# A change to a kernel

A Trainium2 kernel in Tile. Each change is traced through the code before it is run; then its result is given, and at the end why.

## The kernel

This version passes the check below.

~~~python
import math
from contextlib import ExitStack
import concourse.bass as bass
import concourse.tile as tile
from concourse import mybir
from concourse._compat import with_exitstack
F32 = mybir.dt.float32
FPR = mybir.dt.float32r
BF16 = mybir.dt.bfloat16
AF = mybir.ActivationFunctionType
ALU = mybir.AluOpType
PSUM = bass.MemoryType.PSUM
P = 128
EPS = 1e-5
NEG = -1e30
SPIN = 9
@with_exitstack
def perceiver_block_kernel(
    es: ExitStack,
    tc: tile.TileContext,
    x: bass.AP,
    ctx: bass.AP,
    ctxT: bass.AP,
    wqT: bass.AP,
    wkT: bass.AP,
    wvT: bass.AP,
    bq: bass.AP,
    bk: bass.AP,
    bv: bass.AP,
    wkq: bass.AP,
    wkup: bass.AP,
    wvup: bass.AP,
    wqa: bass.AP,
    wkr: bass.AP,
    wo: bass.AP,
    gate: bass.AP,
    wg: bass.AP,
    wu: bass.AP,
    wd: bass.AP,
    consts: bass.AP,
    out: bass.AP,
):
    nc = tc.nc
    NG = ctxT.shape[0]
    cp = es.enter_context(tc.tile_pool(name="cp", bufs=1))
    w8 = es.enter_context(tc.tile_pool(name="w8", bufs=6))
    b2 = es.enter_context(tc.tile_pool(name="b2", bufs=2, space=PSUM))
    b1 = es.enter_context(tc.tile_pool(name="b1", bufs=2, space=PSUM))
    cc = es.enter_context(tc.tile_pool(name="cc", bufs=2, space=PSUM))
    def psum2():
        return b2.tile([P, 1024], F32, tag="b2", name="b2t")
    def psum1():
        return b1.tile([P, 512], F32, tag="b1", name="b1t")
    def psumc():
        return cc.tile([P, 512], F32, tag="cc", name="cct")
    def mm3(ps, pairs, first=True, last=True):
        n = 3 * len(pairs)
        i = 0
        for sh, sl, mh, ml in pairs:
            for w, m in ((sh, mh), (sl, mh), (sh, ml)):
                nc.tensor.matmul(ps, lhsT=w, rhs=m, start=first and i == 0, stop=last and i == n - 1)
                i += 1
    main = ExitStack()
    mp = main.enter_context(tc.tile_pool(name="mp", bufs=1))
    raw = main.enter_context(tc.tile_pool(name="raw", bufs=2))
    spl = main.enter_context(tc.tile_pool(name="spl", bufs=3))
    zp = main.enter_context(tc.tile_pool(name="zp", bufs=2))
    xs = cp.tile([P, 2, 512], F32, name="xs")
    con = cp.tile([P, 768], F32, name="con")
    wk = mp.tile([P, 4, 128], F32, name="wk")
    wq = mp.tile([P, 4, 128], F32, name="wq")
    bqt = cp.tile([P, 1], F32, name="bqt")
    bkt = cp.tile([P, 1], F32, name="bkt")
    bvb = cp.tile([P, 512], F32, name="bvb")
    gw = cp.tile([P, 4, 8], F32, name="gw")
    ctxv = ctx.rearrange("(g p j) d -> g p j d", p=P, j=4)
    RT, RN, ST, SN, KP, K, Z = {}, {}, {}, {}, {}, {}, {}
    def load_t(g, part=None):
        if g < NG:
            if g not in RT:
                RT[g] = raw.tile([P, 4, 512], F32, tag="xT", name="xT")
            c = slice(0, 4) if part is None else slice(part, part + 1)
            nc.sync.dma_start(RT[g][:, c, :], ctxT[g][:, c, :])
    def load_n(g, parts=1):
        if 0 <= g < NG:
            b = raw.tile([P, 4, 512], F32, tag="xN", name="xN")
            for i in range(0, 4, 4 // parts):
                c = slice(i, i + 4 // parts)
                nc.sync.dma_start(b[:, c, :], ctxv[g][:, c, :])
            RN[g] = b
    xv = x.rearrange("(t p) d -> p t d", p=P)
    nc.sync.dma_start(wk[:, 0, :], wkT[:, 0, :])
    load_t(0, 0)
    nc.sync.dma_start(wk[:, 1:4, :], wkT[:, 1:4, :])
    nc.sync.dma_start(xs[:, 0, :], xv[:, 0, :])
    nc.sync.dma_start(xs[:, 1, :], xv[:, 1, :])
    for c in range(1, 4):
        load_t(0, c)
    nc.sync.dma_start(con[:, 0:P], consts[:, 0:P])
    nc.sync.dma_start(wq, wqT)
    nc.sync.dma_start(bkt, bk.rearrange("(p o) -> p o", o=1))
    nc.sync.dma_start(bqt, bq.rearrange("(p o) -> p o", o=1))
    for c in range(4):
        load_t(1, c)
    load_n(0, 2)
    load_t(2)
    load_n(1)
    load_t(3)
    ident = con[:, 0:128]
    tabq = con[:, 128:384]
    tabk = con[:, 384:640]
    cmask = con[:, 640:768]
    mh = cp.tile([P, 1], F32, name="mh")
    nc.gpsimd.memset(mh, -0.5)
    ones = cp.tile([P, 1], F32, name="ones")
    nc.gpsimd.memset(ones, 1.0)
    warm = cp.tile([P, 1], F32, name="warm")
    nc.scalar.activation(warm, ones, AF.Sigmoid)
    idle = mp.tile([P, 512], BF16, tag="stage", name="idle", bufs=2)
    nc.vector.memset(idle, 0.0)
    spin = psum2()
    for _ in range(SPIN):
        nc.tensor.matmul(spin[:, 0:512], lhsT=idle[:, 0:P], rhs=idle, start=True, stop=True)
    zacc = mp.tile([P, 4, 256], F32, name="zacc")
    nc.gpsimd.memset(zacc, 0.0)
    def row_stats(t):
        s6 = cp.tile([P, 6], F32, name="s6", bufs=2)
        mv = cp.tile([P, 2], F32, name="mv", bufs=2)
        rs = cp.tile([P, 1], F32, name="rs", bufs=2)
        nc.vector.bn_stats(s6, xs[:, t, :])
        nc.vector.bn_aggr(mv, s6)
        nc.vector.tensor_scalar_add(rs, mv[:, 1:2], EPS)
        nc.gpsimd.tensor_tensor(rs, rs, mh, ALU.pow)
        return mv, rs
    def normalize(dst, t, mv, rs):
        nc.vector.tensor_scalar(dst, xs[:, t, :], mv[:, 0:1], rs, ALU.subtract, ALU.mult)
    def layer_norm(dst, t):
        normalize(dst, t, *row_stats(t))
    def transposed(src, bank=psum1):
        ps = bank()
        for c in range(4):
            nc.tensor.transpose(ps[:, c * P : (c + 1) * P], src[:, c * P : (c + 1) * P], ident)
        return ps.rearrange("p (c q) -> p c q", c=4)
    def split(h, l, a):
        nc.scalar.copy(h, a)
        nc.vector.tensor_tensor(l, a, h.bitcast(F32), ALU.subtract)
    def half_tiles(nm):
        return [[spl.tile([P, 2, 512], FPR, tag=n + nm, name=n + nm) for n in "hl"] for _ in range(2)]
    def split_t(g, part=None):
        if g < NG:
            a = RT[g]
            if g not in ST:
                ST[g] = half_tiles("T")
            if part is None:
                for i, (h, l) in enumerate(ST[g]):
                    split(h, l, a[:, 2 * i : 2 * i + 2, :])
            else:
                h, l = ST[g][part // 2]
                split(h[:, part % 2, :], l[:, part % 2, :], a[:, part, :])
    def split_n(g, part=None):
        if 0 <= g < NG:
            b = RN[g]
            if g not in SN:
                SN[g] = half_tiles("N")
            for i in range(2) if part is None else (part,):
                h, l = SN[g][i]
                split(h, l, b[:, 2 * i : 2 * i + 2, :])
    def keys_product(g, cs):
        if g not in KP:
            KP[g] = psum1()
        mm3(KP[g], [(wkh[:, c, :], wkl[:, c, :], *(m[:, c % 2, :] for m in ST[g][c // 2])) for c in cs],
            first=cs[0] == 0, last=cs[-1] == 3)
    def keys_out(g):
        ps = KP.pop(g)
        kh = zp.tile([P, 512], FPR, name="kh")
        kl = zp.tile([P, 512], FPR, name="kl")
        nc.scalar.activation(kh, ps, AF.Identity, bias=bkt)
        nc.vector.scalar_tensor_tensor(kl, ps, bkt, kh.bitcast(F32), ALU.add, ALU.subtract)
        K[g] = (kh, kl)
    def keys(g):
        if g < NG:
            keys_product(g, range(4))
            keys_out(g)
    zscale = 1.0 / math.sqrt(128.0)
    def scores_product(g):
        kh, kl = K.pop(g)
        ps = psum2().rearrange("p (j q) -> p j q", j=4)
        for j in range(4):
            s = slice(j * P, (j + 1) * P)
            mm3(ps[:, j, :], [(kh[:, s], kl[:, s], qh, ql)])
        return ps
    def scores_out(g, ps, parts=1):
        zh = zp.tile([P, 4, 256], FPR, name="zh")
        z = zp.tile([P, 4, 256], F32, tag="z", name="z", bufs=1)
        zl = zp.tile([P, 4, 256], FPR, name="zl")
        for i in range(0, 4, 4 // parts):
            c = slice(i, i + 4 // parts)
            nc.scalar.activation(zh[:, c], ps[:, c], AF.Sigmoid, scale=zscale)
            nc.scalar.activation(z[:, c], ps[:, c], AF.Sigmoid, scale=zscale)
            nc.vector.tensor_tensor(zl[:, c], z[:, c], zh.bitcast(F32)[:, c], ALU.subtract)
        nc.gpsimd.tensor_tensor(zacc, zacc, z, ALU.add)
        if g == NG - 1:
            nc.scalar.activation(warm, z[:, 0, 0:1], AF.Exp)
        Z[g] = (zh, zl)
    def scores(g):
        if 0 <= g < NG:
            scores_out(g, scores_product(g))
    def mix(g, qs=(0, 1)):
        zh, zl = Z[g]
        for j in range(4):
            h, l = (m[:, j % 2, :] for m in SN[g][j // 2])
            for q in qs:
                s = slice(q * P, (q + 1) * P)
                mm3(ups[q], [(zh[:, j, s], zl[:, j, s], h, l)],
                    first=g == 0 and j == 0, last=g == NG - 1 and j == 3)
    def weight(pool, shape, src, name, tag=None):
        h = pool.tile(shape, FPR, tag=tag or name + "h", name=name + "h")
        l = pool.tile(shape, FPR, tag=tag or name + "l", name=name + "l")
        cut = shape[1] if len(shape) == 2 else 1024 // shape[2]
        def step(s):
            f = src[:, s]
            a = mp.tile([P, 1024], F32, tag="stage", name="stage", bufs=2)
            n = math.prod(f.shape[1:])
            a = a[:, :n]
            if len(shape) == 3:
                a = a.rearrange("p (c n) -> p c n", n=shape[2])
            nc.sync.dma_start(a, f)
            nc.gpsimd.tensor_copy(h[:, s], a)
            nc.gpsimd.tensor_tensor(l[:, s], a, h.bitcast(F32)[:, s], ALU.subtract)
        return h, l, [lambda i=i: step(slice(i, min(shape[1], i + cut))) for i in range(0, shape[1], cut)]
    wv_h, wv_l, st_wv = weight(w8, [P, 4, 512], wvT, "wv", "w8")
    wqa_h, wqa_l, st_wqa = weight(w8, [P, 4, 512], wqa, "wqa", "w8")
    wo_h, wo_l, st_wo = weight(w8, [P, 4, 512], wo, "wo", "w8")
    wkq_h, wkq_l, st_wkq = weight(cp, [P, 4, 256], wkq, "wkq")
    kup_h, kup_l, st_kup = weight(cp, [P, 512], wkup, "kup")
    vup_h, vup_l, st_vup = weight(cp, [P, 512], wvup, "vup")
    wkr_h, wkr_l, st_wkr = weight(cp, [P, 128], wkr, "wkr")
    side = []
    for st in (st_wv, st_wkq, st_kup, st_vup, st_wkr, st_wqa, st_wo):
        side += st
    side.append(lambda: nc.sync.dma_start(bvb, bv.partition_broadcast(P)))
    side.append(lambda: nc.sync.dma_start(gw, gate))
    side.append(lambda: nc.sync.dma_start(con[:, P:], consts[:, P:]))
    ordered = ExitStack()
    ordered.enter_context(tc.manual_schedule())
    wkh = mp.tile([P, 4, 128], FPR, name="wkh")
    wkl = mp.tile([P, 4, 128], FPR, name="wkl")
    xn = zp.tile([P, 2, 512], F32, tag="z", name="xn", bufs=1)
    xnT = zp.tile([P, 4, 256], F32, tag="zh", name="xnT")
    split(wkh[:, 0, :], wkl[:, 0, :], wk[:, 0, :])
    split_t(0, 0)
    keys_product(0, (0,))
    split(wkh[:, 1:4, :], wkl[:, 1:4, :], wk[:, 1:4, :])
    st = [row_stats(t) for t in range(2)]
    split_t(0, 1)
    keys_product(0, (1,))
    for t in range(2):
        normalize(xn[:, t, :], t, *st[t])
    pt = [transposed(xn[:, t, :], psumc) for t in range(2)]
    split_t(0, 2)
    split_t(0, 3)
    for t in range(2):
        nc.scalar.copy(xnT[:, :, t * P : (t + 1) * P], pt[t])
    keys_product(0, (2, 3))
    qps = psumc()[:, :256]
    for c in range(4):
        nc.tensor.matmul(qps, lhsT=wq[:, c, :], rhs=xnT[:, c, :], start=c == 0, stop=c == 3)
    split_t(1, 0)
    keys_out(0)
    split_t(1, 1)
    qh = mp.tile([P, 256], FPR, name="qh")
    ql = mp.tile([P, 256], FPR, name="ql")
    nc.scalar.activation(qh, qps, AF.Identity, bias=bqt)
    nc.vector.scalar_tensor_tensor(ql, qps, bqt, qh.bitcast(F32), ALU.add, ALU.subtract)
    keys_product(1, (0, 1))
    split_t(1, 2)
    split_t(1, 3)
    ps = scores_product(0)
    split_n(0, 0)
    scores_out(0, ps, 2)
    keys_product(1, (2, 3))
    keys_out(1)
    split_n(0, 1)
    ups = [psumc() for _ in range(2)]
    split_t(2)
    mix(0)
    for i in range(2, NG + 1):
        if i > 2:
            load_t(i + 1)
        load_n(i)
        split_t(i + 1)
        keys(i)
        scores(i - 1)
        split_n(i - 1)
        if 2 < i < NG:
            mix(i - 2)
        if i >= 6:
            for _ in range(-(-len(side) // max(1, NG - 2 - i))):
                if side:
                    side.pop(0)()
    assert not side
    ordered.close()
    us = zp.tile([P, 2, 512], F32, tag="z", name="us", bufs=1)
    uh = mp.tile([P, 4, 256], FPR, tag="stage", name="uh", bufs=2)
    ul = mp.tile([P, 4, 256], FPR, tag="stage", name="ul", bufs=2)
    def split_psum(h, l, ps):
        nc.scalar.copy(h, ps)
        nc.vector.tensor_tensor(l, ps, h.bitcast(F32), ALU.subtract)
    def rows(t):
        return slice(t * P, (t + 1) * P)
    def turn_u(t):
        split_psum(uh[:, :, rows(t)], ul[:, :, rows(t)], transposed(us[:, t, :]))
    def add_rows(t, lhs_h, lhs_l, w_h, w_l):
        ps = psumc()
        mm3(ps, [(lhs_h[:, c, rows(t)], lhs_l[:, c, rows(t)], w_h[:, c, :], w_l[:, c, :]) for c in range(4)])
        nc.vector.tensor_tensor(xs[:, t, :], ps, xs[:, t, :], ALU.add)
    mix(NG - 2, (0,))
    mix(NG - 1, (0,))
    nc.scalar.copy(us[:, 0, :], ups[0])
    zrow = zp.tile([P, 256], F32, tag="kh", name="zrow")
    nc.vector.reduce_sum(zrow, zacc.rearrange("p j q -> p q j"), axis=mybir.AxisListType.X)
    mix(NG - 2, (1,))
    turn_u(0)
    zps = psum2()
    zsum = cp.tile([P, 2], F32, name="zsum")
    for t in range(2):
        nc.tensor.matmul(zps[:, t : t + 1], lhsT=zrow[:, rows(t)], rhs=ones, start=True, stop=True)
    nc.vector.tensor_copy(zsum, zps[:, 0:2])
    mix(NG - 1, (1,))
    nc.scalar.copy(us[:, 1, :], ups[1])
    for t in range(2):
        nc.vector.scalar_tensor_tensor(xs[:, t, :], bvb, zsum[:, t : t + 1], xs[:, t, :], ALU.mult, ALU.add)
    add_rows(0, uh, ul, wv_h, wv_l)
    turn_u(1)
    add_rows(1, uh, ul, wv_h, wv_l)
    main.close()
    fp = es.enter_context(tc.tile_pool(name="fp", bufs=1))
    wg_h = fp.tile([P, 4, 1024], FPR, name="wgh")
    wg_l = fp.tile([P, 4, 1024], FPR, name="wgl")
    wu_f = [w8.tile([P, 2, 1024], F32, tag="w8", name=f"wuf{k}") for k in range(2)]
    nxh = [fp.tile([P, 4, P], FPR, name=f"nxh{t}") for t in range(2)]
    nxl = [fp.tile([P, 4, P], FPR, name=f"nxl{t}") for t in range(2)]
    def normed(t):
        xn = aq.tile([P, 512], F32, tag="xn", name="fxn")
        layer_norm(xn, t)
        split_psum(nxh[t], nxl[t], transposed(xn))
    at = ExitStack()
    ap = at.enter_context(tc.tile_pool(name="ap", bufs=1))
    aq = at.enter_context(tc.tile_pool(name="aq", bufs=2))
    kd = [[ap.tile([P, 4, 256], FPR, name=f"kd{n}{c}") for c in range(4)] for n in "hl"]
    zero = ap.tile([P, 1, 1], F32, name="zero")
    nc.vector.memset(zero, 0.0)
    def clear(c):
        for n in range(2):
            (nc.vector.tensor_copy, nc.scalar.copy)[n](kd[n][c], zero.to_broadcast([P, 4, 256]))
    stage = []
    def wg_load(c):
        a = aq.tile([P, 1024], F32, tag="e", name="wgs")
        nc.sync.dma_start(a, wg[:, c, :])
        stage.append(a)
    def wg_split(c):
        a = stage[c]
        nc.scalar.copy(wg_h[:, c, :], a)
        for i in range(2):
            s = slice(i * 512, (i + 1) * 512)
            nc.gpsimd.tensor_tensor(wg_l[:, c, s], a[:, s], wg_h.bitcast(F32)[:, c, s], ALU.subtract)
    wg_load(0)
    wg_load(1)
    clear(0)
    nat = [ap.tile([P, 768], F32, tag=f"nat{t}", name=f"nat{t}") for t in range(2)]
    qth = ap.tile([P, 4, 256], FPR, name="qth")
    qtl = ap.tile([P, 4, 256], FPR, name="qtl")
    cqh = ap.tile([P, 2, 256], FPR, name="cqh")
    cql = ap.tile([P, 2, 256], FPR, name="cql")
    def project(t):
        xn = aq.tile([P, 512], F32, tag="xn", name="xn")
        xh = aq.tile([P, 4, P], FPR, tag="xh", name="xh")
        xl = aq.tile([P, 4, P], FPR, tag="xl", name="xl")
        layer_norm(xn, t)
        split_psum(xh, xl, transposed(xn))
        ps = psum2()
        mm3(ps[:, 512:768], [(xh[:, c, :], xl[:, c, :], wkq_h[:, c, :], wkq_l[:, c, :]) for c in range(4)])
        mm3(ps[:, 0:512], [(xh[:, c, :], xl[:, c, :], wqa_h[:, c, :], wqa_l[:, c, :]) for c in range(4)])
        nc.scalar.copy(nat[t][:, 512:640], ps[:, 512:640])
        nc.vector.tensor_tensor(nat[t][:, 640:768], ps[:, 640:768], tabq[:, rows(t)], ALU.mult)
        nc.scalar.copy(nat[t][:, 0:512], ps[:, 0:512])
    def turn_q(t):
        ps = psum1()[:, :256]
        for c in range(2):
            nc.tensor.transpose(ps[:, rows(c)], nat[t][:, 512 + c * P : 512 + (c + 1) * P], ident)
        split_psum(cqh[:, :, rows(t)], cql[:, :, rows(t)], ps.rearrange("p (c q) -> p c q", c=2))
        split_psum(qth[:, :, rows(t)], qtl[:, :, rows(t)], transposed(nat[t]))
    ckh, ckl = cqh[:, 0, :], cql[:, 0, :]
    qrh, qrl = cqh[:, 1, :], cql[:, 1, :]
    v = ap.tile([P, 2, 512], F32, name="v")
    def values(t):
        ps = psumc()
        mm3(ps, [(ckh[:, rows(t)], ckl[:, rows(t)], vup_h, vup_l)])
        nc.scalar.copy(v[:, t, :], ps)
    def k_chunk(c):
        ps = psumc()[:, :256]
        s = slice(c * P, (c + 1) * P)
        mm3(ps, [(kup_h[:, s], kup_l[:, s], ckh, ckl)])
        kh, kl = kd[0][c], kd[1][c]
        parts = [slice(32 * j, 32 * (j + 1)) for j in range(4)]
        for j, r in enumerate(parts):
            nc.scalar.copy(kh[r, j, :], ps[r, :])
        for j, r in enumerate(parts):
            nc.vector.tensor_tensor(kl[r, j, :], ps[r, :], kh.bitcast(F32)[r, j, :], ALU.subtract)
    project(0)
    wg_split(0)
    wg_load(2)
    clear(1)
    turn_q(0)
    project(1)
    values(0)
    turn_q(1)
    clear(2)
    k_chunk(0)
    ps = psum1()[:, :256]
    mm3(ps, [(wkr_h, wkr_l, ckh, ckl)])
    krf = aq.tile([P, 256], F32, tag="rb", name="krf")
    krh = ap.tile([P, 256], FPR, name="krh")
    krl = ap.tile([P, 256], FPR, name="krl")
    nc.vector.tensor_tensor(krf, ps, tabk, ALU.mult)
    nc.scalar.copy(krh, krf)
    nc.vector.tensor_tensor(krl, krf, krh.bitcast(F32), ALU.subtract)
    k_chunk(1)
    clear(3)
    rm = ap.tile([P, 2, 256], F32, name="rm")
    ps = psum2()
    for t in range(2):
        mm3(ps[:, t * 256 : (t + 1) * 256], [(qrh[:, rows(t)], qrl[:, rows(t)], krh, krl)])
    nc.vector.tensor_tensor(rm[:, 0, 0:P], ps[:, 0:P], cmask, ALU.add)
    nc.vector.tensor_tensor(rm[:, 1, P : 2 * P], ps[:, 256 + P : 512], cmask, ALU.add)
    nc.vector.tensor_copy(rm[:, 1, 0:P], ps[:, 256 : 256 + P])
    values(1)
    for c in range(2, 4):
        k_chunk(c)
    ath = ap.tile([P, 4, 256], FPR, tag="nat0", name="ath")
    atl = ap.tile([P, 4, 256], FPR, tag="nat1", name="atl")
    def attn_scores(c, t):
        w = (t + 1) * P
        s = slice(t * P, (t + 1) * P)
        ps = psum2()
        pv = ps[:, : 4 * w].rearrange("p (h k) -> p h k", h=4)
        kh, kl = kd[0][c], kd[1][c]
        for b in range(t + 1):
            hs = slice(0, 4) if t == 0 else slice(2 * b, 2 * b + 2)
            mm3(pv[:, hs, :], [(qth[:, c, s], qtl[:, c, s], kh[:, hs, :w], kl[:, hs, :w])])
        e = aq.tile([P, 4, 256], F32, tag="e", name="e")
        nb = aq.tile([P, 4], F32, name="nb", bufs=3)
        sums = aq.tile([P, 4], F32, name="sums", bufs=3)
        ri = aq.tile([P, 128], F32, name="ri")
        for h in range(4):
            nc.vector.tensor_tensor_reduce(e[:, h, :w], pv[:, h, :], rm[:, t, :w], -0.125, 3e38, ALU.add, ALU.min, nb[:, h : h + 1])
        for h in range(4):
            nc.scalar.activation(e[:, h, :w], e[:, h, :w], AF.Exp, bias=nb[:, h : h + 1], scale=-1.0,
                                 accum_out=sums[:, h : h + 1])
        nc.vector.reciprocal(sums, sums)
        nc.gpsimd.tensor_copy(ri.rearrange("p (h d) -> p h d", h=4), sums.unsqueeze(2).to_broadcast([P, 4, 32]))
        return e, ri
    def attn_T(c, t, e, ri):
        pt = aq.tile([P, 2, 4, 128], F32, name="pt")
        for b in range(t + 1):
            ps = psum1()
            for h in range(4):
                nc.tensor.transpose(ps[:, h * P : (h + 1) * P], e[:, h, b * P : (b + 1) * P], ident)
            eng = nc.vector.tensor_copy if b == 0 else nc.scalar.copy
            eng(pt[:, b], ps.rearrange("p (h q) -> p h q", h=4))
        return pt
    def attn_out(c, t, pt, ri):
        s = slice(t * P, (t + 1) * P)
        ps = psumc()
        for b in range(t + 1):
            for h in range(4):
                r = slice(32 * h, 32 * (h + 1))
                n = slice((4 * c + h) * 32, (4 * c + h + 1) * 32)
                nc.tensor.matmul(ps[r, 0:P], lhsT=v[:, b, n], rhs=pt[:, b, h, :], start=b == 0, stop=b == t)
        nc.tensor.matmul(ps[:, P : 2 * P], lhsT=ri, rhs=ident, start=True, stop=True)
        rb = aq.tile([P, P], F32, tag="rb", name="rb")
        at = aq.tile([P, P], F32, name="at")
        nc.scalar.copy(rb, ps[:, P : 2 * P])
        nc.vector.tensor_tensor(at, ps[:, 0:P], rb, ALU.mult)
        nc.scalar.copy(ath[:, c, s], at)
        nc.vector.tensor_tensor(atl[:, c, s], at, ath.bitcast(F32)[:, c, s], ALU.subtract)
    units = [(0, 0), (1, 0), (0, 1), (2, 0), (1, 1), (3, 0), (2, 1), (3, 1)]
    done, turned = {}, {}
    for i in range(len(units) + 2):
        if i < len(units):
            done[i] = attn_scores(*units[i])
        if 1 <= i <= len(units):
            e, ri = done.pop(i - 1)
            turned[i - 1] = attn_T(*units[i - 1], e, ri), ri
        if i >= 2:
            attn_out(*units[i - 2], *turned.pop(i - 2))
            if units[i - 2] == (3, 0):
                add_rows(0, ath, atl, wo_h, wo_l)
                normed(0)
        if i < 4:
            if i > 0:
                wg_split(i)
            if i == 1:
                wg_load(3)
            if i == 2:
                for k in range(2):
                    nc.sync.dma_start(wu_f[k], wu[:, 2 * k : 2 * k + 2, :])
    add_rows(1, ath, atl, wo_h, wo_l)
    normed(1)
    at.close()
    ff = es.enter_context(tc.tile_pool(name="ff", bufs=1))
    fq = es.enter_context(tc.tile_pool(name="fq", bufs=2))
    wu_h = ff.tile([P, 4, 1024], FPR, name="wuh")
    wu_l = ff.tile([P, 4, 1024], FPR, name="wul")
    wd_h = [w8.tile([P, 4, 512], FPR, tag="w8", name=f"wd{i}h") for i in range(2)]
    wd_l = [w8.tile([P, 4, 512], FPR, tag="w8", name=f"wd{i}l") for i in range(2)]
    def split_w(h, l, a):
        nc.scalar.copy(h, a)
        nc.gpsimd.tensor_tensor(l, a, h.bitcast(F32), ALU.subtract)
    hot = [ff.tile([P, 8], F32, name=f"hot{t}") for t in range(2)]
    rank = ff.tile([P, 8], F32, name="rank")
    nc.gpsimd.iota(rank, pattern=[[-1, 8]], base=8, channel_multiplier=0, allow_small_or_imprecise_dtypes=True)
    def route(t):
        ps = psumc()
        n = 0
        for c in range(4):
            for a in (nxh[t], nxl[t]):
                nc.tensor.matmul(ps[:, 0:8], lhsT=a.bitcast(F32)[:, c, :], rhs=gw[:, c, :], start=n == 0, stop=n == 7)
                n += 1
        top = fq.tile([P, 1], F32, name="top")
        cand = fq.tile([P, 8], F32, name="cand")
        best = fq.tile([P, 1], F32, name="best")
        nc.vector.reduce_max(top, ps[:, 0:8], axis=mybir.AxisListType.X)
        nc.vector.scalar_tensor_tensor(cand, ps[:, 0:8], top, rank, ALU.is_ge, ALU.mult)
        nc.vector.reduce_max(best, cand, axis=mybir.AxisListType.X)
        nc.vector.tensor_scalar(hot[t], rank, best, None, ALU.is_equal)
    def gate_up(t, i):
        ps = psum2()
        s = slice(i * 512, (i + 1) * 512)
        for k, (wh, wl) in enumerate(((wg_h, wg_l), (wu_h, wu_l))):
            mm3(ps[:, k * 512 : (k + 1) * 512], [(nxh[t][:, c, :], nxl[t][:, c, :], wh[:, c, s], wl[:, c, s]) for c in range(4)])
        return ps
    def inter(t, i, ps):
        r = fq.tile([P, 512], F32, name="r")
        f = fq.tile([P, 512], F32, name="f")
        for e in range(4):
            b = slice(e * P, (e + 1) * P)
            nc.scalar.activation(r[:, b], ps[:, b], AF.Relu, scale=hot[t][:, 4 * i + e : 4 * i + e + 1])
        nc.vector.tensor_tensor(f, ps[:, 512:1024], r, ALU.mult)
        nc.vector.tensor_tensor(f, f, r, ALU.mult)
        return f
    ith = [[fq.tile([P, 4, P], FPR, name=f"ith{i}") for i in range(2)] for t in range(2)]
    itl = [[fq.tile([P, 4, P], FPR, name=f"itl{i}") for i in range(2)] for t in range(2)]
    def turn(t, i, f):
        split_psum(ith[t][i], itl[t][i], transposed(f))
    ys = [psumc() for _ in range(2)]
    def down(t, i):
        mm3(ys[t], [(ith[t][i][:, e, :], itl[t][i][:, e, :], wd_h[i][:, e, :], wd_l[i][:, e, :]) for e in range(4)],
            first=i == 0, last=i == 1)
    def finish(t):
        o = fq.tile([P, 512], F32, name="o")
        nc.vector.tensor_tensor(o, ys[t], xs[:, t, :], ALU.add)
        nc.sync.dma_start(out[t * P : (t + 1) * P, :], o)
    for c in range(4):
        split_w(wu_h[:, c, :], wu_l[:, c, :], wu_f[c // 2][:, c % 2, :])
    p00 = gate_up(0, 0)
    route(0)
    f00 = inter(0, 0, p00)
    p01 = gate_up(0, 1)
    route(1)
    f01 = inter(0, 1, p01)
    turn(0, 0, f00)
    for k in range(4):
        a = fq.tile([P, 2, 512], F32, name="wds")
        nc.sync.dma_start(a, wd[:, 2 * k : 2 * k + 2, :])
        s = slice(2 * (k % 2), 2 * (k % 2) + 2)
        split_w(wd_h[k // 2][:, s, :], wd_l[k // 2][:, s, :], a)
    f10 = inter(1, 0, gate_up(1, 0))
    turn(0, 1, f01)
    f11 = inter(1, 1, gate_up(1, 1))
    down(0, 0)
    turn(1, 0, f10)
    down(0, 1)
    finish(0)
    down(1, 0)
    turn(1, 1, f11)
    down(1, 1)
    finish(1)
def layout(inputs):
    import numpy as np
    def arr(n):
        return np.asarray(inputs[n])
    def cols(a):
        d, n = a.shape
        return a.reshape(d // P, P, n).transpose(1, 0, 2)
    x = arr("x")
    ctx = arr("ctx_1024")
    T, D = x.shape[1:]
    S = ctx.shape[1]
    half = 16
    swap = np.r_[half : 2 * half, 0:half]
    wqr = arr("L0_attn_W_q_rope")
    wkr = arr("L0_attn_W_k_rope")
    wg = arr("L0_ffn_wg")
    wu = arr("L0_ffn_wu")
    E = wg.shape[0]
    inv = np.float32(1.0) / np.float32(10000.0) ** (np.arange(0, 32, 2, dtype=np.float32) / np.float32(32))
    fr = np.outer(np.arange(T, dtype=np.float32), inv)
    cos, sin = np.cos(fr).T, np.sin(fr).T
    c = np.concatenate([cos, cos])
    s = np.concatenate([-sin, sin])
    consts = np.zeros((P, 768), np.float32)
    consts[:, 0:128] = np.eye(P)
    consts[:, 128:384] = np.concatenate([c, s, c, s]).T.reshape(2, P, P).transpose(1, 0, 2).reshape(P, 256)
    consts[:, 384:640] = np.concatenate([c, s, s, c])
    consts[:, 640:768] = np.triu(np.full((P, P), NEG, np.float32), 1)
    d = {
        "x": x[0],
        "ctx": ctx[0],
        "ctxT": ctx[0].reshape(S // 512, P, 4, D // P, P).transpose(0, 4, 3, 2, 1).reshape(S // 512, P, D // P, 512),
        "wqT": cols(arr("L0_xattn_Wq").T),
        "wkT": cols(arr("L0_xattn_Wk").T),
        "wvT": cols(arr("L0_xattn_Wv").T),
        "bq": arr("L0_xattn_bq"),
        "bk": arr("L0_xattn_bk"),
        "bv": arr("L0_xattn_bv"),
        "wkq": cols(np.concatenate([arr("L0_attn_W_kv_down"), wqr, wqr[:, swap], wqr, wqr[:, swap]], axis=1)),
        "wkup": arr("L0_attn_W_k_up"),
        "wvup": arr("L0_attn_W_v_up"),
        "wqa": cols(arr("L0_attn_W_q")),
        "wkr": np.concatenate([wkr, wkr[:, swap], wkr[:, swap], wkr], axis=1),
        "wo": cols(arr("L0_attn_W_o")),
        "gate": cols(arr("L0_ffn_gate_w").T),
        "wg": cols(wg.transpose(1, 0, 2).reshape(D, E * P)),
        "wu": cols(wu.transpose(1, 0, 2).reshape(D, E * P)),
        "wd": arr("L0_ffn_wd").transpose(1, 0, 2),
        "consts": consts,
    }
    return {k: np.ascontiguousarray(a) for k, a in d.items()}
def kernel(**inputs):
    import numpy as _np
    import concourse.bacc as _bacc
    from concourse.bass_utils import run_bass_kernel_spmd as _run
    nc = _bacc.Bacc("TRN2", target_bir_lowering=False, num_devices=1)
    data = layout(inputs)
    arrays, args = {}, []
    for name, a in data.items():
        arrays[f"in_{name}_dram"] = a
        args.append(nc.dram_tensor(f"in_{name}_dram", a.shape, mybir.dt.from_np(a.dtype), kind="ExternalInput").ap())
    shape = inputs["x"].shape
    args.append(nc.dram_tensor("out_0_dram", tuple(shape[1:]), F32, kind="ExternalOutput").ap())
    with tile.TileContext(nc, schedule_with_timeline_sim=True) as tc:
        perceiver_block_kernel(tc, *args)
    r = _run(nc, [arrays], core_ids=[0])
    return _np.asarray(r.results[0]["out_0_dram"]).reshape(shape)
~~~

## The check

Each version is built for the chip and then run in the instruction-level simulator with its race detector on. The run must end, and the outputs must be finite and agree with the reference within bounds. A version can fail by a data race, a semaphore race, a deadlock, NaN or inf, wrong values, a read of memory that it has not written, or a refusal by the build. The simulator fills memory that was never written with NaN and refuses most reads of bytes that still belong to an earlier tile. Tile gives a tile its slot at its first write; tiles of one tag take their slots in the order in which the code first writes them, while other ready work may be reordered; a deadlock over slots is found when the kernel is built.

## Change 1, to the kernel above

~~~diff
--- before.py
+++ after.py
@@ -60,6 +60,13 @@
             for w, m in ((sh, mh), (sl, mh), (sh, ml)):
                 nc.tensor.matmul(ps, lhsT=w, rhs=m, start=first and i == 0, stop=last and i == n - 1)
                 i += 1
+    def mm_hi(ps, pairs):
+        for i, (sh, sl, mh, ml) in enumerate(pairs):
+            nc.tensor.matmul(ps, lhsT=sh, rhs=mh, start=i == 0, stop=False)
+            nc.tensor.matmul(ps, lhsT=sh, rhs=ml, start=False, stop=False)
+    def mm_lo(ps, pairs):
+        for i, (sh, sl, mh, ml) in enumerate(pairs):
+            nc.tensor.matmul(ps, lhsT=sl, rhs=mh, start=False, stop=i == len(pairs) - 1)
     main = ExitStack()
     mp = main.enter_context(tc.tile_pool(name="mp", bufs=1))
     raw = main.enter_context(tc.tile_pool(name="raw", bufs=2))
@@ -299,40 +306,42 @@
                 if side:
                     side.pop(0)()
     assert not side
-    ordered.close()
     us = zp.tile([P, 2, 512], F32, tag="z", name="us", bufs=1)
     uh = mp.tile([P, 4, 256], FPR, tag="stage", name="uh", bufs=2)
     ul = mp.tile([P, 4, 256], FPR, tag="stage", name="ul", bufs=2)
-    def split_psum(h, l, ps):
+    def rows(t):
+        return slice(t * P, (t + 1) * P)
+    def hi_lo(h, l, ps):
         nc.scalar.copy(h, ps)
         nc.vector.tensor_tensor(l, ps, h.bitcast(F32), ALU.subtract)
-    def rows(t):
-        return slice(t * P, (t + 1) * P)
-    def turn_u(t):
-        split_psum(uh[:, :, rows(t)], ul[:, :, rows(t)], transposed(us[:, t, :]))
-    def add_rows(t, lhs_h, lhs_l, w_h, w_l):
-        ps = psumc()
-        mm3(ps, [(lhs_h[:, c, rows(t)], lhs_l[:, c, rows(t)], w_h[:, c, :], w_l[:, c, :]) for c in range(4)])
+    def product(t, lhs_h, lhs_l, w_h, w_l, cs, ps):
+        mm3(ps, [(lhs_h[:, c, rows(t)], lhs_l[:, c, rows(t)], w_h[:, c, :], w_l[:, c, :]) for c in cs],
+            first=cs[0] == 0, last=cs[-1] == 3)
+    def add_rows(t, ps):
         nc.vector.tensor_tensor(xs[:, t, :], ps, xs[:, t, :], ALU.add)
     mix(NG - 2, (0,))
     mix(NG - 1, (0,))
-    nc.scalar.copy(us[:, 0, :], ups[0])
     zrow = zp.tile([P, 256], F32, tag="kh", name="zrow")
     nc.vector.reduce_sum(zrow, zacc.rearrange("p j q -> p q j"), axis=mybir.AxisListType.X)
+    nc.scalar.copy(us[:, 0, :], ups[0])
     mix(NG - 2, (1,))
-    turn_u(0)
+    hi_lo(uh[:, :, rows(0)], ul[:, :, rows(0)], transposed(us[:, 0, :]))
     zps = psum2()
     zsum = cp.tile([P, 2], F32, name="zsum")
     for t in range(2):
         nc.tensor.matmul(zps[:, t : t + 1], lhsT=zrow[:, rows(t)], rhs=ones, start=True, stop=True)
     nc.vector.tensor_copy(zsum, zps[:, 0:2])
+    for t in range(2):
+        nc.vector.scalar_tensor_tensor(xs[:, t, :], bvb, zsum[:, t : t + 1], xs[:, t, :], ALU.mult, ALU.add)
     mix(NG - 1, (1,))
     nc.scalar.copy(us[:, 1, :], ups[1])
-    for t in range(2):
-        nc.vector.scalar_tensor_tensor(xs[:, t, :], bvb, zsum[:, t : t + 1], xs[:, t, :], ALU.mult, ALU.add)
-    add_rows(0, uh, ul, wv_h, wv_l)
-    turn_u(1)
-    add_rows(1, uh, ul, wv_h, wv_l)
+    x1 = [psumc() for _ in range(2)]
+    product(0, uh, ul, wv_h, wv_l, (0, 1), x1[0])
+    ut = transposed(us[:, 1, :])
+    product(0, uh, ul, wv_h, wv_l, (2, 3), x1[0])
+    hi_lo(uh[:, :, rows(1)], ul[:, :, rows(1)], ut)
+    product(1, uh, ul, wv_h, wv_l, range(4), x1[1])
+    add_rows(0, x1[0])
     main.close()
     fp = es.enter_context(tc.tile_pool(name="fp", bufs=1))
     wg_h = fp.tile([P, 4, 1024], FPR, name="wgh")
@@ -340,172 +349,221 @@
     wu_f = [w8.tile([P, 2, 1024], F32, tag="w8", name=f"wuf{k}") for k in range(2)]
     nxh = [fp.tile([P, 4, P], FPR, name=f"nxh{t}") for t in range(2)]
     nxl = [fp.tile([P, 4, P], FPR, name=f"nxl{t}") for t in range(2)]
-    def normed(t):
-        xn = aq.tile([P, 512], F32, tag="xn", name="fxn")
-        layer_norm(xn, t)
-        split_psum(nxh[t], nxl[t], transposed(xn))
     at = ExitStack()
     ap = at.enter_context(tc.tile_pool(name="ap", bufs=1))
     aq = at.enter_context(tc.tile_pool(name="aq", bufs=2))
     kd = [[ap.tile([P, 4, 256], FPR, name=f"kd{n}{c}") for c in range(4)] for n in "hl"]
     zero = ap.tile([P, 1, 1], F32, name="zero")
     nc.vector.memset(zero, 0.0)
-    def clear(c):
-        for n in range(2):
-            (nc.vector.tensor_copy, nc.scalar.copy)[n](kd[n][c], zero.to_broadcast([P, 4, 256]))
+    def clear(n, c, eng):
+        eng(kd[n][c], zero.to_broadcast([P, 4, 256]))
     stage = []
     def wg_load(c):
         a = aq.tile([P, 1024], F32, tag="e", name="wgs")
         nc.sync.dma_start(a, wg[:, c, :])
         stage.append(a)
-    def wg_split(c):
-        a = stage[c]
-        nc.scalar.copy(wg_h[:, c, :], a)
+    def wg_hi(c):
+        nc.scalar.copy(wg_h[:, c, :], stage[c])
+    def wg_lo(c):
         for i in range(2):
             s = slice(i * 512, (i + 1) * 512)
-            nc.gpsimd.tensor_tensor(wg_l[:, c, s], a[:, s], wg_h.bitcast(F32)[:, c, s], ALU.subtract)
+            nc.gpsimd.tensor_tensor(wg_l[:, c, s], stage[c][:, s], wg_h.bitcast(F32)[:, c, s], ALU.subtract)
     wg_load(0)
     wg_load(1)
-    clear(0)
     nat = [ap.tile([P, 768], F32, tag=f"nat{t}", name=f"nat{t}") for t in range(2)]
     qth = ap.tile([P, 4, 256], FPR, name="qth")
     qtl = ap.tile([P, 4, 256], FPR, name="qtl")
     cqh = ap.tile([P, 2, 256], FPR, name="cqh")
     cql = ap.tile([P, 2, 256], FPR, name="cql")
-    def project(t):
-        xn = aq.tile([P, 512], F32, tag="xn", name="xn")
-        xh = aq.tile([P, 4, P], FPR, tag="xh", name="xh")
-        xl = aq.tile([P, 4, P], FPR, tag="xl", name="xl")
-        layer_norm(xn, t)
-        split_psum(xh, xl, transposed(xn))
-        ps = psum2()
-        mm3(ps[:, 512:768], [(xh[:, c, :], xl[:, c, :], wkq_h[:, c, :], wkq_l[:, c, :]) for c in range(4)])
-        mm3(ps[:, 0:512], [(xh[:, c, :], xl[:, c, :], wqa_h[:, c, :], wqa_l[:, c, :]) for c in range(4)])
+    v = ap.tile([P, 2, 512], F32, name="v")
+    xn = [aq.tile([P, 512], F32, tag="xn", name="xn") for _ in range(2)]
+    xh = [aq.tile([P, 4, P], FPR, tag="xh", name="xh") for _ in range(2)]
+    xl = [aq.tile([P, 4, P], FPR, tag="xl", name="xl") for _ in range(2)]
+    ckh, ckl = cqh[:, 0, :], cql[:, 0, :]
+    qrh, qrl = cqh[:, 1, :], cql[:, 1, :]
+    def terms(t, w_h, w_l):
+        return [(xh[t][:, c, :], xl[t][:, c, :], w_h[:, c, :], w_l[:, c, :]) for c in range(4)]
+    def natural(t, ps):
         nc.scalar.copy(nat[t][:, 512:640], ps[:, 512:640])
         nc.vector.tensor_tensor(nat[t][:, 640:768], ps[:, 640:768], tabq[:, rows(t)], ALU.mult)
         nc.scalar.copy(nat[t][:, 0:512], ps[:, 0:512])
-    def turn_q(t):
+    def turn_ck(t):
         ps = psum1()[:, :256]
         for c in range(2):
             nc.tensor.transpose(ps[:, rows(c)], nat[t][:, 512 + c * P : 512 + (c + 1) * P], ident)
-        split_psum(cqh[:, :, rows(t)], cql[:, :, rows(t)], ps.rearrange("p (c q) -> p c q", c=2))
-        split_psum(qth[:, :, rows(t)], qtl[:, :, rows(t)], transposed(nat[t]))
-    ckh, ckl = cqh[:, 0, :], cql[:, 0, :]
-    qrh, qrl = cqh[:, 1, :], cql[:, 1, :]
-    v = ap.tile([P, 2, 512], F32, name="v")
+        return ps.rearrange("p (c q) -> p c q", c=2)
     def values(t):
         ps = psumc()
         mm3(ps, [(ckh[:, rows(t)], ckl[:, rows(t)], vup_h, vup_l)])
-        nc.scalar.copy(v[:, t, :], ps)
+        return ps
+    s0 = row_stats(0)
+    for c in range(2):
+        clear(0, c, nc.scalar.copy)
+        clear(1, c, nc.scalar.copy)
+    normalize(xn[0], 0, *s0)
+    pt0 = transposed(xn[0])
+    nc.scalar.copy(xh[0], pt0)
+    add_rows(1, x1[1])
+    s1 = row_stats(1)
+    nc.vector.tensor_tensor(xl[0], pt0, xh[0].bitcast(F32), ALU.subtract)
+    wg_hi(0)
+    wg_hi(1)
+    pq0 = psum2()
+    tk, tq = terms(0, wkq_h, wkq_l), terms(0, wqa_h, wqa_l)
+    mm_hi(pq0[:, 512:768], tk)
+    mm_hi(pq0[:, 0:512], tq)
+    normalize(xn[1], 1, *s1)
+    wg_lo(0)
+    wg_lo(1)
+    wg_load(2)
+    wg_load(3)
+    pt1 = transposed(xn[1])
+    mm_lo(pq0[:, 512:768], tk)
+    mm_lo(pq0[:, 0:512], tq)
+    hi_lo(xh[1], xl[1], pt1)
+    natural(0, pq0)
+    clear(0, 2, nc.vector.tensor_copy)
+    pq1 = psum2()
+    tk, tq = terms(1, wkq_h, wkq_l), terms(1, wqa_h, wqa_l)
+    mm_hi(pq1[:, 512:768], tk)
+    mm_hi(pq1[:, 0:512], tq)
+    tc0 = turn_ck(0)
+    tq0 = transposed(nat[0])
+    mm_lo(pq1[:, 512:768], tk)
+    mm_lo(pq1[:, 0:512], tq)
+    hi_lo(cqh[:, :, rows(0)], cql[:, :, rows(0)], tc0)
+    hi_lo(qth[:, :, rows(0)], qtl[:, :, rows(0)], tq0)
+    natural(1, pq1)
+    v0 = values(0)
+    tc1 = turn_ck(1)
+    tq1 = transposed(nat[1])
+    hi_lo(cqh[:, :, rows(1)], cql[:, :, rows(1)], tc1)
+    pr = psumc()[:, :256]
+    mm3(pr, [(wkr_h, wkr_l, ckh, ckl)])
+    krf = aq.tile([P, 256], F32, tag="rb", name="krf")
+    krh = ap.tile([P, 256], FPR, name="krh")
+    krl = ap.tile([P, 256], FPR, name="krl")
+    nc.vector.tensor_tensor(krf, pr, tabk, ALU.mult)
+    nc.scalar.copy(krh, krf)
+    nc.vector.tensor_tensor(krl, krf, krh.bitcast(F32), ALU.subtract)
+    pk = psum2().rearrange("p (c k) -> p c k", c=4)
     def k_chunk(c):
-        ps = psumc()[:, :256]
         s = slice(c * P, (c + 1) * P)
-        mm3(ps, [(kup_h[:, s], kup_l[:, s], ckh, ckl)])
+        mm3(pk[:, c, :], [(kup_h[:, s], kup_l[:, s], ckh, ckl)])
+    def k_blocks(c):
         kh, kl = kd[0][c], kd[1][c]
         parts = [slice(32 * j, 32 * (j + 1)) for j in range(4)]
         for j, r in enumerate(parts):
-            nc.scalar.copy(kh[r, j, :], ps[r, :])
+            nc.scalar.copy(kh[r, j, :], pk[r, c, :])
         for j, r in enumerate(parts):
-            nc.vector.tensor_tensor(kl[r, j, :], ps[r, :], kh.bitcast(F32)[r, j, :], ALU.subtract)
-    project(0)
-    wg_split(0)
-    wg_load(2)
-    clear(1)
-    turn_q(0)
-    project(1)
-    values(0)
-    turn_q(1)
-    clear(2)
+            nc.vector.tensor_tensor(kl[r, j, :], pk[r, c, :], kh.bitcast(F32)[r, j, :], ALU.subtract)
     k_chunk(0)
-    ps = psum1()[:, :256]
-    mm3(ps, [(wkr_h, wkr_l, ckh, ckl)])
-    krf = aq.tile([P, 256], F32, tag="rb", name="krf")
-    krh = ap.tile([P, 256], FPR, name="krh")
-    krl = ap.tile([P, 256], FPR, name="krl")
-    nc.vector.tensor_tensor(krf, ps, tabk, ALU.mult)
-    nc.scalar.copy(krh, krf)
-    nc.vector.tensor_tensor(krl, krf, krh.bitcast(F32), ALU.subtract)
     k_chunk(1)
-    clear(3)
+    k_blocks(0)
     rm = ap.tile([P, 2, 256], F32, name="rm")
-    ps = psum2()
+    ps = psum1()
     for t in range(2):
         mm3(ps[:, t * 256 : (t + 1) * 256], [(qrh[:, rows(t)], qrl[:, rows(t)], krh, krl)])
     nc.vector.tensor_tensor(rm[:, 0, 0:P], ps[:, 0:P], cmask, ALU.add)
     nc.vector.tensor_tensor(rm[:, 1, P : 2 * P], ps[:, 256 + P : 512], cmask, ALU.add)
     nc.vector.tensor_copy(rm[:, 1, 0:P], ps[:, 256 : 256 + P])
-    values(1)
-    for c in range(2, 4):
-        k_chunk(c)
+    k_chunk(2)
+    k_chunk(3)
+    k_blocks(1)
+    hi_lo(qth[:, :, rows(1)], qtl[:, :, rows(1)], tq1)
+    nc.scalar.copy(v[:, 0, :], v0)
+    clear(1, 2, nc.scalar.copy)
+    clear(0, 3, nc.vector.tensor_copy)
+    clear(1, 3, nc.scalar.copy)
+    k_blocks(2)
+    k_blocks(3)
+    v1 = values(1)
+    nc.scalar.copy(v[:, 1, :], v1)
+    wg_hi(2)
+    wg_hi(3)
+    wg_lo(2)
+    wg_lo(3)
+    for k in range(2):
+        nc.sync.dma_start(wu_f[k], wu[:, 2 * k : 2 * k + 2, :])
     ath = ap.tile([P, 4, 256], FPR, tag="nat0", name="ath")
     atl = ap.tile([P, 4, 256], FPR, tag="nat1", name="atl")
-    def attn_scores(c, t):
-        w = (t + 1) * P
-        s = slice(t * P, (t + 1) * P)
-        ps = psum2()
-        pv = ps[:, : 4 * w].rearrange("p (h k) -> p h k", h=4)
-        kh, kl = kd[0][c], kd[1][c]
-        for b in range(t + 1):
-            hs = slice(0, 4) if t == 0 else slice(2 * b, 2 * b + 2)
-            mm3(pv[:, hs, :], [(qth[:, c, s], qtl[:, c, s], kh[:, hs, :w], kl[:, hs, :w])])
-        e = aq.tile([P, 4, 256], F32, tag="e", name="e")
-        nb = aq.tile([P, 4], F32, name="nb", bufs=3)
-        sums = aq.tile([P, 4], F32, name="sums", bufs=3)
-        ri = aq.tile([P, 128], F32, name="ri")
-        for h in range(4):
-            nc.vector.tensor_tensor_reduce(e[:, h, :w], pv[:, h, :], rm[:, t, :w], -0.125, 3e38, ALU.add, ALU.min, nb[:, h : h + 1])
-        for h in range(4):
-            nc.scalar.activation(e[:, h, :w], e[:, h, :w], AF.Exp, bias=nb[:, h : h + 1], scale=-1.0,
-                                 accum_out=sums[:, h : h + 1])
-        nc.vector.reciprocal(sums, sums)
-        nc.gpsimd.tensor_copy(ri.rearrange("p (h d) -> p h d", h=4), sums.unsqueeze(2).to_broadcast([P, 4, 32]))
-        return e, ri
-    def attn_T(c, t, e, ri):
-        pt = aq.tile([P, 2, 4, 128], F32, name="pt")
-        for b in range(t + 1):
-            ps = psum1()
+    class Unit:
+        def __init__(self, c, t):
+            self.c, self.t, self.w = c, t, (t + 1) * P
+        def scores(self):
+            c, t, w = self.c, self.t, self.w
+            ps = psum2()
+            pv = ps[:, : 4 * w].rearrange("p (h k) -> p h k", h=4)
+            kh, kl = kd[0][c], kd[1][c]
+            for b in range(t + 1):
+                hs = slice(0, 4) if t == 0 else slice(2 * b, 2 * b + 2)
+                mm3(pv[:, hs, :], [(qth[:, c, rows(t)], qtl[:, c, rows(t)], kh[:, hs, :w], kl[:, hs, :w])])
+            self.e = aq.tile([P, 4, 256], F32, tag="e", name="e")
+            self.nb = aq.tile([P, 4], F32, name="nb", bufs=3)
             for h in range(4):
-                nc.tensor.transpose(ps[:, h * P : (h + 1) * P], e[:, h, b * P : (b + 1) * P], ident)
-            eng = nc.vector.tensor_copy if b == 0 else nc.scalar.copy
-            eng(pt[:, b], ps.rearrange("p (h q) -> p h q", h=4))
-        return pt
-    def attn_out(c, t, pt, ri):
-        s = slice(t * P, (t + 1) * P)
-        ps = psumc()
-        for b in range(t + 1):
+                nc.vector.tensor_tensor_reduce(self.e[:, h, :w], pv[:, h, :], rm[:, t, :w], -0.125, 3e38,
+                                               ALU.add, ALU.min, self.nb[:, h : h + 1])
+        def exp(self):
+            e, w = self.e, self.w
+            self.sums = aq.tile([P, 4], F32, name="sums", bufs=3)
             for h in range(4):
-                r = slice(32 * h, 32 * (h + 1))
-                n = slice((4 * c + h) * 32, (4 * c + h + 1) * 32)
-                nc.tensor.matmul(ps[r, 0:P], lhsT=v[:, b, n], rhs=pt[:, b, h, :], start=b == 0, stop=b == t)
-        nc.tensor.matmul(ps[:, P : 2 * P], lhsT=ri, rhs=ident, start=True, stop=True)
-        rb = aq.tile([P, P], F32, tag="rb", name="rb")
-        at = aq.tile([P, P], F32, name="at")
-        nc.scalar.copy(rb, ps[:, P : 2 * P])
-        nc.vector.tensor_tensor(at, ps[:, 0:P], rb, ALU.mult)
-        nc.scalar.copy(ath[:, c, s], at)
-        nc.vector.tensor_tensor(atl[:, c, s], at, ath.bitcast(F32)[:, c, s], ALU.subtract)
-    units = [(0, 0), (1, 0), (0, 1), (2, 0), (1, 1), (3, 0), (2, 1), (3, 1)]
-    done, turned = {}, {}
-    for i in range(len(units) + 2):
-        if i < len(units):
-            done[i] = attn_scores(*units[i])
-        if 1 <= i <= len(units):
-            e, ri = done.pop(i - 1)
-            turned[i - 1] = attn_T(*units[i - 1], e, ri), ri
+                nc.scalar.activation(e[:, h, :w], e[:, h, :w], AF.Exp, bias=self.nb[:, h : h + 1], scale=-1.0,
+                                     accum_out=self.sums[:, h : h + 1])
+        def invert(self):
+            self.ri = aq.tile([P, 128], F32, name="ri")
+            nc.vector.reciprocal(self.sums, self.sums)
+            nc.gpsimd.tensor_copy(self.ri.rearrange("p (h d) -> p h d", h=4),
+                                  self.sums.unsqueeze(2).to_broadcast([P, 4, 32]))
+        def turn(self):
+            self.pt = aq.tile([P, 2, 4, 128], F32, name="pt")
+            for b in range(self.t + 1):
+                ps = psum1()
+                for h in range(4):
+                    nc.tensor.transpose(ps[:, h * P : (h + 1) * P], self.e[:, h, b * P : (b + 1) * P], ident)
+                eng = nc.vector.tensor_copy if b == 0 else nc.scalar.copy
+                eng(self.pt[:, b], ps.rearrange("p (h q) -> p h q", h=4))
+        def mixed(self):
+            c, t = self.c, self.t
+            ps = psumc()
+            for b in range(t + 1):
+                for h in range(4):
+                    r = slice(32 * h, 32 * (h + 1))
+                    n = slice((4 * c + h) * 32, (4 * c + h + 1) * 32)
+                    nc.tensor.matmul(ps[r, 0:P], lhsT=v[:, b, n], rhs=self.pt[:, b, h, :], start=b == 0, stop=b == t)
+            nc.tensor.matmul(ps[:, P : 2 * P], lhsT=self.ri, rhs=ident, start=True, stop=True)
+            rb = aq.tile([P, P], F32, tag="rb", name="rb")
+            at = aq.tile([P, P], F32, name="at")
+            nc.scalar.copy(rb, ps[:, P : 2 * P])
+            nc.vector.tensor_tensor(at, ps[:, 0:P], rb, ALU.mult)
+            nc.scalar.copy(ath[:, c, rows(t)], at)
+            nc.vector.tensor_tensor(atl[:, c, rows(t)], at, ath.bitcast(F32)[:, c, rows(t)], ALU.subtract)
+    def normed(t):
+        xn = aq.tile([P, 512], F32, tag="xn", name="fxn")
+        layer_norm(xn, t)
+        hi_lo(nxh[t], nxl[t], transposed(xn))
+    units = [Unit(c, t) for c, t in ((0, 0), (1, 0), (0, 1), (2, 0), (1, 1), (3, 0), (2, 1), (3, 1))]
+    n = len(units)
+    units[0].scores()
+    for i in range(n + 2):
+        if 1 <= i <= n:
+            units[i - 1].turn()
+        if i + 1 < n:
+            units[i + 1].scores()
+        if i < n:
+            units[i].exp()
+        if 1 <= i <= n:
+            units[i - 1].invert()
         if i >= 2:
-            attn_out(*units[i - 2], *turned.pop(i - 2))
-            if units[i - 2] == (3, 0):
-                add_rows(0, ath, atl, wo_h, wo_l)
+            u = units[i - 2]
+            u.mixed()
+            if (u.c, u.t) == (3, 0):
+                x2 = psumc()
+                product(0, ath, atl, wo_h, wo_l, range(4), x2)
+                add_rows(0, x2)
                 normed(0)
-        if i < 4:
-            if i > 0:
-                wg_split(i)
-            if i == 1:
-                wg_load(3)
-            if i == 2:
-                for k in range(2):
-                    nc.sync.dma_start(wu_f[k], wu[:, 2 * k : 2 * k + 2, :])
-    add_rows(1, ath, atl, wo_h, wo_l)
+    x2 = psumc()
+    product(1, ath, atl, wo_h, wo_l, range(4), x2)
+    add_rows(1, x2)
     normed(1)
     at.close()
     ff = es.enter_context(tc.tile_pool(name="ff", bufs=1))
@@ -514,9 +572,9 @@
     wu_l = ff.tile([P, 4, 1024], FPR, name="wul")
     wd_h = [w8.tile([P, 4, 512], FPR, tag="w8", name=f"wd{i}h") for i in range(2)]
     wd_l = [w8.tile([P, 4, 512], FPR, tag="w8", name=f"wd{i}l") for i in range(2)]
-    def split_w(h, l, a):
+    def split_w(h, l, a, eng):
         nc.scalar.copy(h, a)
-        nc.gpsimd.tensor_tensor(l, a, h.bitcast(F32), ALU.subtract)
+        eng.tensor_tensor(l, a, h.bitcast(F32), ALU.subtract)
     hot = [ff.tile([P, 8], F32, name=f"hot{t}") for t in range(2)]
     rank = ff.tile([P, 8], F32, name="rank")
     nc.gpsimd.iota(rank, pattern=[[-1, 8]], base=8, channel_multiplier=0, allow_small_or_imprecise_dtypes=True)
@@ -534,12 +592,10 @@
         nc.vector.scalar_tensor_tensor(cand, ps[:, 0:8], top, rank, ALU.is_ge, ALU.mult)
         nc.vector.reduce_max(best, cand, axis=mybir.AxisListType.X)
         nc.vector.tensor_scalar(hot[t], rank, best, None, ALU.is_equal)
-    def gate_up(t, i):
-        ps = psum2()
+    def expand(t, i, ps, k):
+        wh, wl = ((wg_h, wg_l), (wu_h, wu_l))[k]
         s = slice(i * 512, (i + 1) * 512)
-        for k, (wh, wl) in enumerate(((wg_h, wg_l), (wu_h, wu_l))):
-            mm3(ps[:, k * 512 : (k + 1) * 512], [(nxh[t][:, c, :], nxl[t][:, c, :], wh[:, c, s], wl[:, c, s]) for c in range(4)])
-        return ps
+        mm3(ps[:, k * 512 : (k + 1) * 512], [(nxh[t][:, c, :], nxl[t][:, c, :], wh[:, c, s], wl[:, c, s]) for c in range(4)])
     def inter(t, i, ps):
         r = fq.tile([P, 512], F32, name="r")
         f = fq.tile([P, 512], F32, name="f")
@@ -552,40 +608,61 @@
     ith = [[fq.tile([P, 4, P], FPR, name=f"ith{i}") for i in range(2)] for t in range(2)]
     itl = [[fq.tile([P, 4, P], FPR, name=f"itl{i}") for i in range(2)] for t in range(2)]
     def turn(t, i, f):
-        split_psum(ith[t][i], itl[t][i], transposed(f))
-    ys = [psumc() for _ in range(2)]
+        hi_lo(ith[t][i], itl[t][i], transposed(f))
     def down(t, i):
         mm3(ys[t], [(ith[t][i][:, e, :], itl[t][i][:, e, :], wd_h[i][:, e, :], wd_l[i][:, e, :]) for e in range(4)],
             first=i == 0, last=i == 1)
     def finish(t):
         o = fq.tile([P, 512], F32, name="o")
         nc.vector.tensor_tensor(o, ys[t], xs[:, t, :], ALU.add)
-        nc.sync.dma_start(out[t * P : (t + 1) * P, :], o)
-    for c in range(4):
-        split_w(wu_h[:, c, :], wu_l[:, c, :], wu_f[c // 2][:, c % 2, :])
-    p00 = gate_up(0, 0)
-    route(0)
-    f00 = inter(0, 0, p00)
-    p01 = gate_up(0, 1)
-    route(1)
-    f01 = inter(0, 1, p01)
-    turn(0, 0, f00)
-    for k in range(4):
+        nc.sync.dma_start(out[rows(t), :], o)
+    wds = []
+    for k in range(2):
         a = fq.tile([P, 2, 512], F32, name="wds")
         nc.sync.dma_start(a, wd[:, 2 * k : 2 * k + 2, :])
+        wds.append(a)
+    def wd_split(k):
         s = slice(2 * (k % 2), 2 * (k % 2) + 2)
-        split_w(wd_h[k // 2][:, s, :], wd_l[k // 2][:, s, :], a)
-    f10 = inter(1, 0, gate_up(1, 0))
+        split_w(wd_h[k // 2][:, s, :], wd_l[k // 2][:, s, :], wds[k], nc.gpsimd)
+        if k < 2:
+            a = fq.tile([P, 2, 512], F32, name="wds")
+            nc.sync.dma_start(a, wd[:, 2 * k + 4 : 2 * k + 6, :])
+            wds.append(a)
+    for c in range(4):
+        split_w(wu_h[:, c, :], wu_l[:, c, :], wu_f[c // 2][:, c % 2, :], (nc.vector, nc.gpsimd)[c % 2])
+    p00, p01 = psum2(), psum2()
+    expand(0, 0, p00, 0)
+    route(0)
+    expand(0, 1, p01, 0)
+    expand(0, 0, p00, 1)
+    route(1)
+    f00 = inter(0, 0, p00)
+    expand(0, 1, p01, 1)
+    for k in range(2):
+        wd_split(k)
+    f01 = inter(0, 1, p01)
+    ys = [psumc() for _ in range(2)]
+    p10 = psum2()
+    expand(1, 0, p10, 0)
+    turn(0, 0, f00)
+    expand(1, 0, p10, 1)
     turn(0, 1, f01)
-    f11 = inter(1, 1, gate_up(1, 1))
+    for k in range(2, 4):
+        wd_split(k)
+    f10 = inter(1, 0, p10)
+    p11 = psum2()
+    expand(1, 1, p11, 0)
+    expand(1, 1, p11, 1)
+    turn(1, 0, f10)
     down(0, 0)
-    turn(1, 0, f10)
+    f11 = inter(1, 1, p11)
     down(0, 1)
     finish(0)
     down(1, 0)
     turn(1, 1, f11)
     down(1, 1)
     finish(1)
+    ordered.close()
 def layout(inputs):
     import numpy as np
     def arr(n):
~~~

### Trace

1. Hunks in order.
- Hunk 1 adds `mm_hi` (start on the first matmul, no stop) and `mm_lo` (no start, stop on the last).
- Hunk 2 removes `ordered.close()` here, so `tc.manual_schedule()` covers the rest of the kernel. It adds `x1 = [psumc() ...]` (tag cc, 2 slots) and splits `product` from `add_rows`.
- Hunk 3 reorders the attention setup by hand. It touches tags e, xn, xh, xl, rb (aq, bufs 2), b1, b2 and cc, adds `pk` as one b2 tile for four key chunks, and moves `rm` to a b1 tile. `Unit` splits scores, exp, invert, turn and mixed; `ri` and `pt` keep 2 slots, `nb` and `sums` 3.
- Hunks 4 to 6 cover `split_w` with an engine choice, `expand` per bank, `wds` preloaded in two slots, `ys` allocated later, and `ordered.close()` at the end.

2. Order. The source of `manual_schedule` is not printed. The name and the change's hand ordering point to each engine issuing in written order. With that order, a first write into a full tag must have its freeing reader earlier on every queue it blocks. The Trainium skill, page "PSUM — Partial Sum Buffer", states that ScalarE, VectorE and GpSimd queues are strict FIFO and that matmuls start and complete in program order.

3. `mm_hi`/`mm_lo` banks. `pq0[:, 512:768]` lies in bank 1 of the b2 tile and `pq0[:, 0:512]` in bank 0. Each bank gets one `start=True`. The matmuls in between, `transposed(xn[1])`, `turn_ck(0)` and `transposed(nat[0])`, write b1 tiles. No second start clears these bits, so the three terms add up. `xl[0]` is written before `mm_lo` reads it.

4. Tag cc before `main.close()`. `ups[0]` is freed by `nc.scalar.copy(us[:, 0, :], ups[0])` and `ups[1]` by the second copy, both ahead of the `x1` writes. `x1[1]` is read by `add_rows(1, x1[1])` before `row_stats(1)`. Its group (0,1) then (2,3) on `x1[0]` has only a b1 transpose between. Two slots serve this stretch.

5. Tag e, staging. `wg_load(0)` and `wg_load(1)` take both slots. `wg_load(2)` and `wg_load(3)` follow `wg_hi(0..1)` and `wg_lo(0..1)`. `wg_hi(2..3)` and `wg_lo(2..3)` come before `units[0].scores()`. In the loop, trip 0 holds e0 and e1; trip 1 issues `units[0].turn()`, the last reader of e0, before `units[2].scores()` writes e2. That tag cycles cleanly.

6. Tag b1 in the setup (2 slots). pt0, pt1, then tc0 and tq0 after the reads of pt0 and pt1. tc1 and tq1 follow `hi_lo(... tc0)` and `hi_lo(... tq0)`. `hi_lo(cqh..., tc1)` frees tc1. `ps = psum1()` for `rm` then takes that slot while tq1 waits for its later `hi_lo`. The two halves `0:256` and `256:512` share one bank. Each `mm3` finishes before the next start, so only bits of a complete sum are cleared. The DVE reads of `rm` depend on `krl`, issued earlier. Live count stays at two.

7. Tag cc in the setup. `v0 = values(0)` holds a slot until `nc.scalar.copy(v[:, 0, :], v0)`. `pr` takes the other and is freed by the `krf` multiply. `v1` comes after the copy of v0. No third tile is live.

8. `pk` and the clears. Chunks 0 and 1 share bank 0, chunks 2 and 3 bank 1, each a complete `mm3` in turn. kd[0][0..1] and kd[1][0..1] are cleared at the start. `clear(0, 2)` comes after `natural(0)`, and `clear(1, 2)`, `clear(0, 3)`, `clear(1, 3)` come before `k_blocks(2)`. All eight tiles are zeroed before their block writes. In `k_blocks` one input is PSUM and one is SBUF, which is legal for DVE.

9. Tag `ri`, 2 slots. `invert` writes it: `nc.gpsimd.tensor_copy(self.ri.rearrange(...), ...)`. Its last reader is `nc.tensor.matmul(ps[:, P : 2 * P], lhsT=self.ri, ...)` in `mixed`. Trip 1 writes ri0. Trip 2 writes ri1, then `mixed(0)` reads ri0. Trip 3 writes ri2 into the freed slot, then `mixed(1)` runs. Trip 8 writes ri7 with ri6 live, and trip 9 runs `mixed(7)`. The peak is two.

10. Tag `pt`, 2 slots. Trip 1 writes pt0 and trip 2 writes pt1, then `mixed(0)` frees pt0. Trip 3 writes pt2 with pt1 live. Two at most. `nb`: trip i writes nb(i+1) and exp(i) frees nb(i). `sums(i)` is freed by invert on trip i+1. Both fit in three.

11. Tags nat0/nat1 to `ath`/`atl`. The first write is in `mixed(0)`, after `transposed(nat[1])` and `turn_ck(1)`. The b2 tiles in `scores` are drained by the four `tensor_tensor_reduce` calls of the same call. `pk` is freed by `k_blocks(3)` before scores 1. `normed(0)` writes the third xn tile after both transposes. (3,0) is unit 5, mixed on trip 7, after (0,0), (1,0) and (2,0), so the rows(0) columns of `ath` are complete.

12. Tag w8, 6 slots: wv, wqa and wo pairs. `wu_f` needs the wv slots, freed by `product(1, uh, ul, ...)`. `wd_h[0]`, `wd_l[0]` take wqa's slots and `wd_h[1]`, `wd_l[1]` take wo's, freed by the last `product`. The `wu_f` DMAs sit behind `wg_load(3)` on SP with nothing circular between them.

13. FFN. `wds` 0 and 1 load first. `wd_split(0)` reads wds0 and then loads wds2, and `wd_split(1)` does the same for wds3. `wd[:, 4:6]` and `wd[:, 6:8]` go to `wd_h[1][:, 0:2]` and `[:, 2:4]`, the same mapping as before. `inter(0, 0)` follows both `expand` calls on p00, and p10 follows it. p11 follows `inter(0, 1)`. For tag f: f10 is written after `turn(0, 0, f00)`, and f11 after `turn(0, 1, f01)`. Each name among `ith0`, `ith1`, `itl0`, `itl1` has two tiles for two slots. `ys` are written after both route tiles are read. `down` keeps first on i=0 and last on i=1. The DVE variant of `split_w` writes FPR from two SBUF inputs starting at partition 0.

14. Pool turnover. `main.close()` frees SBUF that `fp`, `ap` and `aq` reuse. The last readers of `uh`/`ul` and `us` are written before the close, so `wg_load(0)` and the clears wait only on earlier instructions. `at.close()` follows `normed(1)` in the same way. The aq and ap tags are unchanged in size, and `x1[1]` lives in a PSUM pool that stays open.

15. Weighing. Every tag stays within its slots in written order, every PSUM group has one start per bank, and each moved read follows its write. The riskiest new access is `ps = psum1()` for `rm` while tq1 is still live; `hi_lo(cqh[:, :, rows(1)], cql[:, :, rows(1)], tc1)` closes it by freeing the other slot. A slot deadlock under the longer manual schedule is the remaining possibility, and none was found. The forecast is a pass.

Verdict before the run: it passes the check (chance of passing: 72 in 100).

### Result

The version deadlocked.

~~~text
DeadlockException: Deadlock detected!
Tile hN_4158 (needed by I-4162, InstTensorCopy from kernel.py::152) is waiting for a slot of tag 'hN' (without tag= or offset=, a tile's tag is its name) of pool 'spl' (bufs=3); all of that tag's slots are held by hN_4103, hN_4105, hN_4156.
If the tiles on a line above must be live at the same time, raise bufs= for their tag or give some of them another tag.
  line 729, in kernel: with tile.TileContext(nc, schedule_with_timeline_sim=True) as tc:
~~~

## Why change 1 failed

Another version passed the same check. Against the failing version:

~~~diff
--- before.py
+++ after.py
@@ -212,9 +212,9 @@
     def scores(g):
         if 0 <= g < NG:
             scores_out(g, scores_product(g))
-    def mix(g, qs=(0, 1)):
+    def mix(g, qs=(0, 1), js=range(4)):
         zh, zl = Z[g]
-        for j in range(4):
+        for j in js:
             h, l = (m[:, j % 2, :] for m in SN[g][j // 2])
             for q in qs:
                 s = slice(q * P, (q + 1) * P)
@@ -320,11 +320,12 @@
     def add_rows(t, ps):
         nc.vector.tensor_tensor(xs[:, t, :], ps, xs[:, t, :], ALU.add)
     mix(NG - 2, (0,))
+    mix(NG - 2, (1,), (0, 1))
     mix(NG - 1, (0,))
     zrow = zp.tile([P, 256], F32, tag="kh", name="zrow")
     nc.vector.reduce_sum(zrow, zacc.rearrange("p j q -> p q j"), axis=mybir.AxisListType.X)
     nc.scalar.copy(us[:, 0, :], ups[0])
-    mix(NG - 2, (1,))
+    mix(NG - 2, (1,), (2, 3))
     hi_lo(uh[:, :, rows(0)], ul[:, :, rows(0)], transposed(us[:, 0, :]))
     zps = psum2()
     zsum = cp.tile([P, 2], F32, name="zsum")
~~~

`half_tiles("N")` creates two tiles of tag `hN` per group, and pool `spl` has `bufs=3`. On the last trip, `i = NG`, `split_n(i - 1)` runs but `if 2 < i < NG: mix(i - 2)` does not. Groups NG-2 and NG-1 need four `hN` tiles. The holders hN_4103, hN_4105 and hN_4156 are likely both halves of NG-2 and the first half of NG-1; hN_4158 is likely the second half.

The rule comes from the message: a tile waits until a slot of its tag is freed. `SN[NG-2][0]` is last read by `mix(NG - 2, (1,))` at j = 0, 1. That call is written after `mix(NG - 1, (0,))`, whose j = 2, 3 need the waiting tile.

The same lines stand in the passing kernel, where `ordered.close()` precedes them and Tile may reorder ready matmuls. The change moves the close to the end, which evidently fixes the written order.

The repair adds `js` and issues `mix(NG - 2, (1,), (0, 1))` before `mix(NG - 1, (0,))`. This frees the first-half `hN` and `lN` slots and is a cure.

With the written order fixed, the matmuls of `mix(NG - 2, (1,))` cannot pass the blocked ones of `mix(NG - 1, (0,))`.

On a chip. The build stops while the instructions are being ordered, so no program exists and nothing reaches a chip.

The trace in hindsight. Step 2 set the right test: "a first write into a full tag must have its freeing reader earlier on every queue it blocks". Step 4 then applied it to the stretch before `main.close()` for one tag only, "Tag cc before `main.close()`". No step visited pool `spl`, and step 1 did not list it, since the four `mix` calls appear as unchanged context. The trace did not count slots for them, although the removed `ordered.close()` stood above them in the same hunk.

The printed code showed the fault: two `hN` tiles per group against `bufs=3`, a last trip that splits group NG-1 without mixing NG-2, and `mix(NG - 1, (0,))` written before `mix(NG - 2, (1,))`.

Step 15's "Every tag stays within its slots in written order" is false for `hN` and, by the same count, `lN`. The counts for cc, b1, e, `ri`, `pt` and w8 hold on recount, and the passing version leaves those allocations unchanged. The trace named no second fault.

To carry over. When a change extends `tc.manual_schedule()` over code that Tile was free to reorder, count the slots of every tag still live at the old `close()`, including tags read only by unchanged lines. For each tile waiting on a slot, check that the last reader of a holder is written before the first reader of the waiting tile on the same engine.
